# A change to a kernel

A Trainium2 kernel in raw Bass. Each change is traced through the code before it is run; then its result is given, and at the end why.

## The inputs

From the reference program:

~~~python
kernel_name = 'mk_seq_preln_d1_jaxref_r2_f092b4'
_drawn_inputs = setup_inputs
def setup_inputs(seed: int=0):
    np.random.seed(seed)
    _w = jnp.asarray
    def _L0_attn_setup():
        import jax, jax.numpy as jnp
        import numpy as np
        import math
        B, L, D, N = (8, 2048, 512, 16)
        key = jax.random.key(seed)
        k1, k2, k3, k4, k5, k6 = jax.random.split(key, 6)
        return {'x': jax.random.normal(k1, (B, L, D), dtype=jnp.float32), 'delta': jax.random.normal(k2, (D, N, 1), dtype=jnp.float32), 'alpha': jax.random.normal(k3, (D, N, 1), dtype=jnp.float32), 'beta': jax.random.normal(k4, (D, N, 1), dtype=jnp.float32), 'gamma': jax.random.normal(k5, (D, N), dtype=jnp.float32), 'omega': jax.random.normal(k6, (D,), dtype=jnp.float32)}
    _L0_attn_in = _L0_attn_setup()
    def _L0_ffn_setup():
        import jax, jax.numpy as jnp
        import numpy as np
        SL, BS, HS = (1024, 4, 512)
        FF = 2048
        E, RANK, TOPK = (8, 64, 2)
        key = jax.random.key(seed)
        ks = jax.random.split(key, 7)
        s = 0.02
        return {'x': jax.random.normal(ks[0], (SL, BS, HS), jnp.float32), 'expert_weights': jax.random.uniform(ks[1], (SL * BS, TOPK), jnp.float32), 'expert_indices': jax.random.randint(ks[2], (SL * BS, TOPK), 0, E).astype(jnp.int32), 'w1_A': jax.random.normal(ks[3], (E * RANK, HS), jnp.float32) * s, 'w1_B': jax.random.normal(ks[4], (E * RANK, FF), jnp.float32) * s, 'w2_A': jax.random.normal(ks[5], (E * RANK, FF), jnp.float32) * s, 'w2_B': jax.random.normal(ks[6], (E * RANK, HS), jnp.float32) * s}
    _L0_ffn_in = _L0_ffn_setup()
    _d = {'L0_attn_x': _L0_attn_in['x'], 'L0_attn_delta': _L0_attn_in['delta'], 'L0_attn_alpha': _L0_attn_in['alpha'], 'L0_attn_beta': _L0_attn_in['beta'], 'L0_attn_gamma': _L0_attn_in['gamma'], 'L0_attn_omega': _L0_attn_in['omega'], 'L0_ffn_expert_weights': _L0_ffn_in['expert_weights'], 'L0_ffn_expert_indices': _L0_ffn_in['expert_indices'], 'L0_ffn_w1_A': _L0_ffn_in['w1_A'], 'L0_ffn_w1_B': _L0_ffn_in['w1_B'], 'L0_ffn_w2_A': _L0_ffn_in['w2_A'], 'L0_ffn_w2_B': _L0_ffn_in['w2_B']}
    _x0 = _d['L0_attn_x']
    _d['L0_attn_x'] = jax.random.normal(jax.random.fold_in(jax.random.key(seed), 1), (8, 4096, 512), dtype=_x0.dtype)
    del _x0
    return _d
def setup_inputs(seed=0):
    import zlib
    import numpy as np
    out = dict(_drawn_inputs(seed))
    spreads = {}
    factors = {'L0_ffn_expert_weights': 8.0,
     'L0_ffn_w1_A': 8.0,
     'L0_ffn_w1_B': 8.0,
     'L0_ffn_w2_A': 8.0,
     'L0_ffn_w2_B': 8.0}
    for name, (base, spread) in spreads.items():
        noise = np.random.default_rng([zlib.crc32(name.encode()), seed]).standard_normal(out[name].shape)
        drawn = base * np.exp(spread * noise) if base else spread * noise
        out[name] = jnp.asarray(drawn.astype(out[name].dtype))
    for name, factor in factors.items():
        out[name] = (out[name] * factor).astype(out[name].dtype)
    return out
~~~

## The kernel

This version passes the check below. Parts that the changes do not touch are left out, as marked.

~~~python
from contextlib import ExitStack
import concourse.bass as bass
from concourse import mybir
F32 = mybir.dt.float32
I32 = mybir.dt.int32
ALU = mybir.AluOpType
ACT = mybir.ActivationFunctionType
AX_X = mybir.AxisListType.X
P = 128
FAR = 1e36
TINY = 1e-30
EPS = 1e-5
def wait(eng, sem, value):
    if isinstance(value, int) and value <= 0:
        return
    eng.wait_ge(sem, value)
def now(eng, *values):
    for v in values:
        if not isinstance(v, int):
            eng.compute_val(v)
# ... lines 21 to 24 left out
def build(nc, x, delta, alpha, beta, gamma, omega, ew, ei, w1a, w1b, w2a, w2b, out, ei_experts=8):
    B, L, D = x.shape
    N = gamma.shape[1]
    CH = L // P
    HB = P // CH
    NH = B // HB
    DG = D // P
    R = B * CH
    UC = P // N
    NU = D // UC
    UT = P // UC
    KD = 2 * UC
    NK = D // KD
    SB = KD // 2
# ... lines 39 to 45 stand in the diff
    LBUF = 4
    NL = P // LR
# ... lines 48 to 53 stand in the diff
    E = ei_experts
    RANK = w1a.shape[0] // E
    T = ei.shape[0]
    TK = ei.shape[1]
    FF = w1b.shape[1]
    ER = E * RANK
    KC = D // P
    FC = FF // P
    TT = T // P
    QT = 2 * P
# ... lines 64 to 68 left out
    assert T == L and PIECES % 4 == 0
    assert TK * TT == 2 * NK and TT * 4 == P
# ... lines 71 to 77 stand in the diff
        def sb(name, shape, dt=F32):
            return ctx.enter_context(nc.sbuf_tensor(name, shape, dt))
        def sem(name):
            return ctx.enter_context(nc.semaphore(name))
        taps_d = nc.dram_tensor("taps_d", [NK, SB, P + ZR, 2], F32).ap()
        decay_d = nc.dram_tensor("decay_d", [NK, P, N, KD], F32).ap()
# ... lines 84 to 92 stand in the diff
        half = sb("half", [P, 2])
        carry = sb("carry", [P, 2, (UC + 1) * P])
        chunk_s = sb("chunk_s", [P, 2, P])
        shift_s = sb("shift_s", [P, 2, HB, CH])
        state = sb("state", [P, 2, P])
# ... lines 98 to 102 left out
        ident = sb("ident", [P, P])
        own = sb("own", [P, UC])
        back = sb("back", [P, P])
        decay = sb("decay", [P, 4, P])
# ... lines 107 to 113 stand in the diff
        turned_taps = cen_row[0:SB // 2, 8 * P:16 * P].rearrange("p (h k i d) -> p h k i d", h=2, k=2, d=2)
        zero = xn_row[:, D + 2 * NQ * E:D + 2 * NQ * E + 4 * ZR].rearrange("p (a z) -> p a z", a=2)
        o = D + 2 * NQ * E + 4 * ZR
# ... lines 117 to 131 left out
        o += E * D
        ring2 = xb_all[:, o:o + LR2 * D].rearrange("p (k d) -> p k d", k=LR2)
        o += LR2 * D
        stats2 = xb_all[:, o:o + 6 * P].rearrange("p (r f) -> p r f", f=6)
# ... lines 136 to 146 stand in the diff
        w1as = dk[:].rearrange("p h m -> p (h m)").rearrange("p (c h r) -> p c h r", c=KC, h=2)
        route_a = carry[:].rearrange("p k c -> p (k c)")[:, 4 * D:4 * D + QT]
        route_o = carry[:].rearrange("p k c -> p (k c)")[:, 0:4 * D].rearrange("p (k h d) -> p k h d", k=2, h=2)
        route_y = chunk_s[:].rearrange("p k r -> p (k r)")
# ... lines 151 to 190 left out
        ps = ctx.enter_context(nc.psum_tensor("ps", [P, 8, 512], F32))
# ... lines 192 to 201 left out
        s_dk = sem("s_dk")
# ... lines 203 to 208 left out
        s_dv = sem("s_dv")
        s_std = sem("s_std")
# ... lines 211 to 217 stand in the diff
        s_tr = sem("s_tr")
        s_sh = sem("s_sh")
        s_ca = sem("s_ca")
        s_st = sem("s_st")
        s_pe = sem("s_pe")
        s_ev = sem("s_ev")
        s_out = sem("s_out")
        s_first = sem("s_first")
        s_outa = sem("s_outa")
# ... lines 227 to 241 left out
        s_wz = sem("s_wz")
# ... lines 243 to 258 left out
        s_yt = sem("s_yt")
        s_wo = sem("s_wo")
# ... lines 261 to 267 stand in the diff
        def tile_half(i):
            return (i // BT) % 2
        xb_row = xb[:].rearrange("p h a b -> p (h a) b")
        def unit_view(eng, i, k):
            row = tile_half(i) * P
            col = (i % BT) * KD + k * UC
            if not isinstance(i, int):
                row, col = eng.snap(row), eng.snap(col)
            return xb_row[:, bass.ds(row, P), bass.ds(col, UC)]
# ... lines 277 to 311 left out
        def over_blocks(eng, g, step):
            step(g * NK, True, False)
            with eng.Fori(g * NK + 1, (g + 1) * NK - 1) as i:
                step(i, False, False)
            step((g + 1) * NK - 1, False, True)
        def tiles_in(i, g):
            return (i // BT) * 16 * PIECES + g * 16 * (TT - PIECES)
        @block.gpsimd
        def _(pool):
            n = 0
            def const(ins):
                nonlocal n
                n += 1
                ins.then_inc(s_const, 1)
                pool.wait_ge(s_const, n)
# ... lines 327 to 331 left out
            const(pool.affine_select(out=own[:], in_=own[:], compare_op=ALU.is_ge, fill=0.0,
                                     base=0, pattern=[[-N, UC]], channel_multiplier=1))
            const(pool.affine_select(out=own[:], in_=own[:], compare_op=ALU.is_ge, fill=0.0,
                                     base=N - 1, pattern=[[N, UC]], channel_multiplier=-1))
            const(pool.iota(back[:], pattern=[[-1, P]], base=P - 1, channel_multiplier=0,
# ... lines 337 to 343 stand in the diff
            const(pool.tensor_scalar(half[:], half[:], -FAR, FAR, ALU.mult, ALU.add))
            cv = far[:, 0:CR].rearrange("p (j t) -> p j t", j=2)
            const(pool.iota(cv, pattern=[[0, 2], [1, P]], base=1, channel_multiplier=0,
# ... lines 347 to 367 left out
            def keep(q):
                for k in range(LBUF):
# ... lines 370 to 376 left out
                    pool.tensor_copy(xb_row[:, bass.ds(at, LR), :], loadbuf[:, k, :, 0:P]).then_inc(s_keep, 1)
# ... lines 378 to 385 left out
            def send(i, k):
# ... lines 387 to 391 left out
                pool.tensor_copy(stage_p[:, k:k + 1], pos_col[:, bass.ds(col, 1)]).then_inc(s_stg, 1)
                pool.tensor_copy(stage_r[:, k, :], row_col[:, bass.ds(at, 2)]).then_inc(s_stg, 1)
# ... lines 394 to 397 left out
                    bounds_check=SL - 1, oob_is_err=False).then_inc(s_scat[k], 16)
            def place_decays(i):
# ... lines 400 to 407 stand in the diff
            def scatter(q, k):
                at = q * 2 if isinstance(q, int) else pool.snap(q * 2)
                for h in range(2):
                    wait(pool, s_s[2 * (1 - k) + h], 16 * ((q + 1) // 2))
                pool.tensor_copy(pick_s[:, 2 * k:2 * k + 2], slot_s[:, bass.ds(at, 2)]).then_inc(s_pk, 1)
                hold(pool, s_pk, q + 1, s_const)
                for h in range(2):
                    hold(pool, s_ys, 2 * q + h + 1, s_const)
                    pool.indirect_dma_start(
                        out=o_tok, out_offset=bass.IndirectOffsetOnAxis(ap=pick_s[:, 2 * k + h:2 * k + h + 1], axis=0),
                        in_=route_o[:, k, h, :], in_offset=None,
                        bounds_check=B * L - 1, oob_is_err=True, compute_op=ALU.add).then_inc(s_s[2 * k + h], 16)
            def centres(g):
                def centre(i, first, final):
                    for k in range(2):
                        u = 2 * i + k
                        wait(pool, s_x, tiles_in(i, g))
# ... lines 425 to 437 left out
            def gather(q, k):
# ... lines 439 to 442 left out
                pool.tensor_copy(pick_g[:, 2 * k:2 * k + 2], slot_g[:, bass.ds(at, 2)]).then_inc(s_pg, 1)
                hold(pool, s_pg, q + 1, s_const)
                for h in range(2):
                    pool.indirect_dma_start(
                        out=tok_x[:, k, h, :], out_offset=None, in_=y_d,
                        in_offset=bass.IndirectOffsetOnAxis(ap=pick_g[:, 2 * k + h:2 * k + h + 1], axis=0),
                        bounds_check=T, oob_is_err=False).then_inc(s_g[2 * k + h], 16)
# ... lines 450 to 454 left out
            def stage_down(q, e, b):
                col = pool.snap(e * RANK)
                wait(pool, s_dn, 4 * (q - 1) + b + 1)
                dst = w2as.rearrange("p (h f) r -> p h f r", h=2)[:, :, 2 * b:2 * b + 2, :]
                src = w2at[:, :, bass.ds(col, RANK)].rearrange("p (h f) r -> p h f r", h=2)[:, :, 2 * b:2 * b + 2, :]
                pool.tensor_copy(dst, src).then_inc(s_w2, 1)
            def tile(q, k, first, rows):
                if is_in(q, NQ - 2):
                    gather(q + 2, k)
                if is_in(q, NQ - 1):
                    e = expert(pool, q + 1)
                    stage_up(q + 1, e)
# ... lines 467 to 484 stand in the diff
            e = expert(pool, 0)
            pool.wait_ge(s_wc, KC)
            stage_up(0, e)
            pool.wait_ge(s_wc, KC + FC)
# ... lines 489 to 491 left out
            pool.wait_ge(s_wz, 1)
# ... lines 493 to 496 left out
        def _(sp):
            def piece(g, t, j, per=PR):
                v = (t % 2) * P + j * per, g * P + j * per, (t % DG) * P
                return [a if isinstance(a, int) else sp.snap(a) for a in v]
            def load_tile(g, t, pieces, stored=None, per=PR):
# ... lines 502 to 523 stand in the diff
            sp.dma_start(idx[:], ei.rearrange("(p j) k -> p j k", p=P)).then_inc(s_idx, 16)
            sp.dma_start(wgt[:], ew.rearrange("(p j) k -> p j k", p=P)).then_inc(s_idx, 16)
# ... lines 526 to 528 left out
            sp.dma_start(om[0:SB // 2], omega.rearrange("(u s d) -> s u d", d=2, s=SB // 2)).then_inc(s_om, 16)
            with sp.Fori(1, NL // LBUF) as q:
                for k in range(LBUF):
                    at = sp.snap(q * (LBUF * LR) + k * LR)
                    read = (q - 1) * LBUF + k + 1
                    now(sp, read)
                    wait(sp, s_free, read)
                    wait(sp, s_keep, read)
                    sp.dma_start(loadbuf[:, k], x_rows[:, bass.ds(at, LR), :])\
                        .then_inc(s_load[k], 16)
            sp.wait_ge(s_const, NCONST)
            sp.dma_start(slot_d.rearrange("(c p) w -> c p w", p=P), slot_init).then_inc(s_slot0, 16)
            sp.dma_start(y_d[T:T + 1].rearrange("a (p z) -> (a p) z", z=4 * ZR),
                         zero[0:D // (4 * ZR)].rearrange("p a z -> p (a z)")).then_inc(s_yz, 16)
# ... lines 543 to 546 left out
            for k in range(2):
                sp.wait_ge(s_tapd[k], 16 * (NK // 2))
            sp.wait_ge(s_dec, 16 * NK)
            def load_weights(i):
# ... lines 551 to 591 stand in the diff
                t0 = g * DG
                tile(g, t0, True, False)
                with sp.Fori(t0 + 1, t0 + DG - 1) as t:
                    tile(g, t, False, False)
                tile(g, t0 + DG - 1, False, True)
            tiles(0)
# ... lines 598 to 617 stand in the diff
                    up_load(1, 1)
            assert w2at_end <= PIECES // 2 * PR * P
            sp.wait_ge(s_outb, 16 * (PIECES // 2))
            w2b_rows = w2b.rearrange("(e r) d -> r e d", r=RANK)
# ... lines 622 to 628 stand in the diff
            sp.wait_ge(s_wt, KC + FC)
            load_tile(1, DG, [0, 1], per=P // TT)
            with sp.Fori(1, TT // 2) as p:
# ... lines 632 to 634 left out
            with sp.Fori(TT // 2, (NQ - 1) // 2) as p:
                for k in range(2):
                    up_load(p * 2 + k, k)
# ... lines 638 to 655 stand in the diff
            act.activation(par[:, 4, :], par[:, 0, :], ACT.Sigmoid).then_inc(s_prep, 1)
            act.activation(par[:, 5, :], par[:, 1, :], ACT.Sigmoid).then_inc(s_prep, 1)
# ... lines 658 to 669 left out
            def decays_out(i, h):
                ii = i if isinstance(i, int) else act.snap(i)
                dst = decay_d[bass.ds(ii, 1)].rearrange("k s n d -> s k (n d)")
                src = decays[:, bass.ds(ii, 1)].rearrange("p k n d -> p k (n d)")
                wait(act, s_cp, i + 1)
                act.dma_start(dst, src).then_inc(s_dec, 16)
                act.dma_start(taps_d[bass.ds(ii, 1), :, 0:P, :].rearrange("z (k s) i d -> s (z k) (i d)", k=2),
                              turned_taps[:, h].rearrange("p k i d -> p k (i d)")).then_inc(s_tapd[h], 16)
            def table_out(i, h):
# ... lines 679 to 683 left out
                for k in range(2):
                    act.activation(turned_taps[:, h, k].rearrange("p i d -> p d i"),
                                   ps[0:SB // 2, 4 * h, 2 * k * P:2 * (k + 1) * P].rearrange("p (d i) -> p d i", d=2),
                                   ACT.Copy)
# ... lines 688 to 694 stand in the diff
            def deviations(g):
                act.wait_ge(s_dv, (g + 1) * DV_STATS - 1)
                act.activation(rstd[:, g * P:(g + 1) * P], var[:, g * P:(g + 1) * P], ACT.Sqrt,
# ... lines 698 to 712 stand in the diff
                    col = 2 * (i % NK) + k
                    if not isinstance(i, int):
                        col = act.snap(col)
# ... lines 716 to 732 stand in the diff
                    act.wait_ge(s_wt, c + 1)
                    act.activation(dst, ps[:, turn_bank(c), :], ACT.Copy).then_inc(s_wc, 1)
            weights_out(0, KC)
            def turned(q):
# ... lines 737 to 750 left out
            def tile(q, k, first, rows):
                for b in range(4):
# ... lines 753 to 757 left out
                    if rows and b in (1, 2):
                        if isinstance(q, int) and q == 1 and b == 1:
                            act.wait_ge(s_outb, 16 * (PIECES // 2))
                        for i in range(2 * b - 2, 2 * b):
                            load2((q - 1) * LR2 + i, i)
                if is_in(q, NQ - 1):
# ... lines 764 to 784 stand in the diff
                    for r in range(LR):
                        at = q * (LBUF * LR) + k * LR + r
                        if not isinstance(q, int):
                            at = dve.snap(at)
                        ins = dve.bn_stats(stats1[:, bass.ds(at, 1), :].rearrange("p a b -> p (a b)"),
                                           loadbuf[:, k, r, :])
                    ins.then_inc(s_free, 1)
# ... lines 792 to 800 left out
            def statistics(g, st_of):
                n = g * DV_STATS
                def chain(ins):
                    nonlocal n
                    n += 1
                    ins.then_inc(s_dv, 1)
# ... lines 807 to 823 left out
            dve.tensor_scalar(par[:, 6, :], par[:, 6, :], -1.0, 1.0, ALU.mult, ALU.add).then_inc(s_prep, 1)
# ... lines 825 to 828 left out
            dve.tensor_scalar(par[:, 3, :], par[:, 3, :], (1.0 / N) ** 0.5, None, ALU.mult).then_inc(s_prep, 1)
# ... lines 830 to 832 left out
            dve.wait_ge(s_tr, 1)
            dve.tensor_copy(rate[:], ps[:, 2, 0:NU]).then_inc(s_prep, 1)
            dve.tensor_copy(coef[:], ps[:, 2, NU:2 * NU]).then_inc(s_prep, 1)
            dve.wait_ge(s_const, NCONST)
            def routing():
                n = 0
                def rt(ins):
                    nonlocal n
                    n += 1
                    ins.then_inc(s_rt, 1)
# ... lines 843 to 896 left out
            row_stats_rest()
# ... lines 898 to 930 stand in the diff
            dve.tensor_copy(slot_w[:], ps[:, 4, NSC:2 * NSC]).then_inc(s_sf, 1)
            dve.wait_ge(s_sf, 4)
            def token_stats(q, k):
                for h in range(2):
                    wait(dve, s_g[2 * k + h], 16 * (q // 2 + 1))
                    dve.bn_stats(tstat[:, k, h, :], tok_x[:, k, h, :]).then_inc(s_ch, 1)
# ... lines 937 to 947 left out
            def rank_in_half(q):
                wait(dve, s_a, q + 1)
                dve.tensor_copy(route_a, ps[:, 5, 0:QT]).then_inc(s_at, 1)
            def rank_out(q):
                wait(dve, s_dn, 4 * (q + 1))
                dve.tensor_copy(route_y, ps[:, 4, 0:QT]).then_inc(s_yt, 1)
# ... lines 954 to 988 left out
        def _(pe):
            pe.wait_ge(s_prep, 9)
            pe.wait_ge(s_const, NCONST)
            pe.transpose(ps[:, 2, 0:NU], par[:, 7, :], ident[0:NU, 0:NU])
            pe.transpose(ps[:, 2, NU:2 * NU], par[:, 4, :], ident[0:NU, 0:NU]).then_inc(s_tr, 1)
            pe.wait_ge(s_rt, 13)
            pe.matmul(ps[:, 3, 0:E], tri, small[:, 0, :], start=True, stop=True)
            pe.matmul(ps[:, 3, E:2 * E], ones, small[:, 0, :], start=True, stop=True).then_inc(s_rp, 1)
            pe.wait_ge(s_om, 16)
            def table(i, h):
                wait(pe, s_cp, i - 1)
                for k in range(2):
# ... lines 1001 to 1007 left out
                    pe.matmul(o[:, :, P - 1], ident[:, 0:SB // 2],
                              om[:, bass.ds(col, 1), :].rearrange("p u d -> p (u d)"),
                              start=False, stop=True, skip_group_check=True)
                    ins = pe.transpose(ps[:, 4 * h + 1, k * P:(k + 1) * P], decay[:, 2 * h + k, :], ident[:])
# ... lines 1012 to 1061 stand in the diff
                    wait(pe, s_wc, c - 3)
                    for m in range(KC):
                        src = load1a[:, m, c * P:(c + 1) * P] if c < KC \
                            else load2a[:, m, (c - KC) * P:(c - KC + 1) * P]
                        ins = pe.transpose(ps[:, turn_bank(c), m * P:(m + 1) * P], src, ident[:])
                    ins.then_inc(s_wt, 1)
# ... lines 1068 to 1070 left out
            pe.transpose(ps[:, 4, NSC:2 * NSC], slots_l[:, :, 1], ident[0:NSC, 0:NSC]).then_inc(s_sf, 1)
            turn_weights(KC, KC + FC)
            pe.wait_ge(s_wc, KC + FC)
            pe.wait_ge(s_sf, 4)
            def turn(q, k):
                wait(pe, s_tn, 2 * q + 2)
                wait(pe, s_ge, 4 * q - 1)
                for c in range(KC):
                    for h in range(2):
                        o = (c % 2) * QT + h * P
                        ins = pe.transpose(ps[:, c // 2, o:o + P], tok_x[:, k, h, c * P:(c + 1) * P], ident[:])
                    if c % 2 == 1:
                        ins.then_inc(s_tt, 1)
            def rank(q):
                wait(pe, s_w1, q + 1)
                wait(pe, s_at, q)
                for c in range(KC):
                    if c % 2 == 0:
                        wait(pe, s_xt, 2 * q + c // 2 + 1)
                    ins = pe.matmul(ps[:, 5, 0:QT], w1as[:, c].rearrange("p h r -> p (h r)"), tok_t[:, c, :],
                                    start=(c == 0), stop=(c == KC - 1))
                ins.then_inc(s_a, 1)
            def up(q, k, b):
# ... lines 1094 to 1097 left out
                for f in range(2):
                    for h in range(2):
                        half_rows = slice(h * RANK, (h + 1) * RANK)
                        c = 2 * b + f
                        ins = pe.matmul(ps[:, 2 * (b % 2) + h, f * QT:(f + 1) * QT],
                                        w1bs[half_rows, k, c * P:(c + 1) * P], route_a[half_rows, :],
                                        start=True, stop=True)
                ins.then_inc(s_up, 1)
            def down(q, b):
# ... lines 1107 to 1110 left out
                for f in range(2):
                    for h in range(2):
                        ins = pe.matmul(ps[h * RANK:(h + 1) * RANK, 4, 0:QT], w2as[:, h * (FC // 2) + 2 * b + f, :],
                                        act_h[:, b % 2, 2 * h + f, :], start=(b == 0 and f == 0),
                                        stop=(b == 3 and f == 1), skip_group_check=True)
                ins.then_inc(s_dn, 1)
# ... lines 1117 to 1142 left out
            rank(0)
            over_tiles(pe, tile)
# ... lines 1145 to 1151 stand in the diff
        "L0_ffn_w2_B"]
def kernel(**inputs):
# ... lines 1154 to 1168 left out
~~~

## The check

Each version is built for the chip and then run in the instruction-level simulator with its race detector on. The run must end, and the outputs must be finite and agree with the reference within bounds. A version can fail by a data race, a semaphore race, a deadlock, NaN or inf, wrong values, a read of memory that it has not written, or a refusal by the build. The simulator fills memory that was never written with NaN and refuses most reads of bytes that still belong to an earlier tile.

## Change 1, to the kernel above

~~~diff
--- before.py
+++ after.py
@@ -39,7 +39,6 @@
     BT = UT // 2
     NT = NH * DG
     NB = NT * BT
-    NI = P + N
     QB = UC // 2
     CR = 2 * P
     LR = 4
@@ -48,6 +47,7 @@
     LR2 = 4
     PIECES = 16
     PR = P // PIECES
+    YP = CH // PR
     WL = 4
     ZR = P // 4
     assert UC == 8 and NH == 2 and HB * NH == B and NL % LBUF == 0
@@ -71,7 +71,7 @@
     assert NQ % 2 == 1 and NQ >= TT + 3 and T + SL <= HB * L and LR2 * TT == P and NSC <= P
     assert T <= L and ER == D and RANK == 64 and TK == 2 and TT % 2 == 0 and FC % 4 == 0
     x_rows = x.rearrange("b (c s) d -> s (b c) d", s=P)
-    o_rows = out.rearrange("b (c t) d -> (b c) t d", t=P)
+    o_rows = out.rearrange("b (c s) d -> s (b c) d", s=P)
     o_tok = out.rearrange("b l d -> (b l) d")
     ctx = ExitStack()
     with ctx:
@@ -84,9 +84,10 @@
         y_d = nc.dram_tensor("y_d", [T + 1, D], F32).ap()
         slot_d = nc.dram_tensor("slot_d", [SL, 2], F32).ap()
         xb = sb("xb", [P, 2, P, P])
-        wb = sb("wb", [P, 2, SB, NI, 2])
+        wb = sb("wb", [P, 2, SB, 2, P])
+        near = sb("near", [P, 2, SB, 3, N])
         dk = sb("dk", [P, 2, N * KD])
-        raw = sb("raw", [P, 2, UC, P])
+        wide = sb("wide", [P, 2 * UC * P])
         cen = sb("cen", [P, 2, UC, P])
         xn = sb("xn", [P, 2, UC, P])
         far = sb("far", [P, CR + P])
@@ -107,7 +108,6 @@
         own_coef = sb("own_coef", [P, 4, UC])
         om = sb("om", [P, NU, 2])
         eps = sb("eps", [P, 1])
-        raw_row = raw[:].rearrange("p k d r -> p (k d r)")
         cen_row = cen[:].rearrange("p k d r -> p (k d r)")
         xn_row = xn[:].rearrange("p k d r -> p (k d r)")
         par = cen_row[0:NU, 0:8 * P].rearrange("p (a b) -> p a b", a=8)
@@ -136,11 +136,10 @@
         assert o + 6 * P <= 2 * P * P
         wb_row = wb[:].rearrange("p h s m d -> p (h s m d)")
         w1at = wb_row[:, 0:KC * ER].rearrange("p (c r) -> p c r", c=KC)
-        o = KC * ER
-        tok_x = wb_row[:, o:o + 4 * D].rearrange("p (k h d) -> p k h d", k=2, h=2)
-        wb_used = o + 4 * D
-        assert wb_used <= 2 * SB * NI * 2
-        w1bs = raw_row.rearrange("p (k f) -> p k f", k=2)
+        assert KC * ER == SB * 2 * P and FF == SB * 2 * P
+        tok_x = wide[:].rearrange("p (k h d) -> p k h d", k=2, h=2)
+        taps_in = wide[:].rearrange("p (s m) -> p s m", s=SB)
+        w1bs = wb_row[:, KC * ER:].rearrange("p (k f) -> p k f", k=2)
         act_h = cen_row.rearrange("p (k f t) -> p k f t", k=2, t=QT)
         tok_t = xn_row[:, 0:KC * QT].rearrange("p (c t) -> p c t", c=KC)
         w2as = xn_row[:, KC * QT:KC * QT + FC * RANK].rearrange("p (f r) -> p f r", f=FC)
@@ -211,7 +210,7 @@
         s_x = sem("s_x")
         s_w = sem("s_w")
         s_cen = sem("s_cen")
-        s_raw = sem("s_raw")
+        s_rev = sem("s_rev")
         s_xn = sem("s_xn")
         s_loc = sem("s_loc")
         s_cs = sem("s_cs")
@@ -261,7 +260,7 @@
         s_ys = sem("s_ys")
         s_pk = sem("s_pk")
         s_s = [sem(f"s_s{k}") for k in range(4)]
-        NCONST = 29
+        NCONST = 30
         NROUTE = 47
         DV_STATS = 9
         block = ctx.enter_context(nc.Block())
@@ -337,7 +336,8 @@
                             allow_small_or_imprecise_dtypes=True))
             const(pool.memset(zero, 0.0))
             const(pool.memset(eps[:], EPS))
-            const(pool.memset(wb[:], 0.0))
+            const(pool.memset(wide[:], 0.0))
+            const(pool.memset(near[:], 0.0))
             const(pool.tensor_tensor(half[:], own[:, 0:2], own[:, 2:4], ALU.add))
             const(pool.tensor_tensor(half[:], half[:], own[:, 4:6], ALU.add))
             const(pool.tensor_tensor(half[:], half[:], own[:, 6:8], ALU.add))
@@ -400,8 +400,8 @@
                 h = i % 2
                 if not isinstance(i, int):
                     h = pool.snap(h)
-                dst = wb[:, bass.ds(h, 1)].rearrange("p h s m d -> p (h s) m d")[:, :, 0:N, :]
-                src = dk[:, bass.ds(h, 1)].rearrange("p h (n s d) -> p (h s) n d", s=SB, d=2)
+                dst = near[:, bass.ds(h, 1)].rearrange("p h s z n -> p (h s) z n")[:, :, 0:3:2, :]
+                src = dk[:, bass.ds(h, 1)].rearrange("p h (n s d) -> p (h s) d n", s=SB, d=2)
                 wait(pool, s_loc, 2 * (i - 1))
                 wait(pool, s_dk, 16 * (i + 1))
                 pool.tensor_copy(dst, src).then_inc(s_wd, 1)
@@ -467,18 +467,18 @@
                     stage_down(q + 1, e, 0)
                 else:
                     pool.wait_ge(s_a, NQ)
-                    pool.memset(wb_row[:, 0:wb_used], 0.0).then_inc(s_wz, 1)
+                    pool.memset(wide[:], 0.0).then_inc(s_wz, 1)
                 if not first:
                     if isinstance(q, int) and q == 1:
                         pool.wait_ge(s_copy, 64)
-                        pool.wait_ge(s_outa, 16 * (PIECES // 2))
+                        pool.wait_ge(s_outa, 16 * (PIECES // 2 - YP))
                         pool.wait_ge(s_outb, 16 * (PIECES // 2))
                     scatter(q - 1, 1 - k)
                 if is_in(q, NQ - 1):
                     for b in range(1, 4):
                         stage_down(q + 1, e, b)
             pool.wait_ge(s_sf, 4)
-            pool.wait_ge(s_first, 16 * PIECES * (DG - 1) + 32)
+            pool.wait_ge(s_first, 16 * YP * DG)
             pool.wait_ge(s_yz, 16)
             gather(0, 0)
             gather(1, 1)
@@ -502,22 +502,29 @@
                 for j in pieces:
                     r0, row, d0 = piece(g, t, j, per)
                     if stored is not None:
-                        wait(sp, s_out, stored + 16 * (j + 1))
-                        if g == 0:
-                            wait(sp, s_first, stored + 16 * (j + 1))
+                        y_done, o_done = stored(j)
+                        wait(sp, s_first, y_done)
+                        wait(sp, s_out, o_done)
                     sp.dma_start(xb_row[:, bass.ds(r0, per), :], x_rows[:, bass.ds(row, per), bass.ds(d0, P)])\
                       .then_inc(s_x, 16)
-            y_rows = y_d[0:T].rearrange("(c t) d -> c t d", t=P)
+            y_rows = y_d[0:T].rearrange("(c s) d -> s c d", s=P)
+            def stored(g, t):
+                def until(j):
+                    if g == 1:
+                        return 0, 16 * (PIECES - YP) * (DG - 1) + 16 * PIECES * (t - DG) + 16 * (j + 1)
+                    if j < YP:
+                        return 16 * YP * t + 16 * (j + 1), 0
+                    return 0, 16 * (PIECES - YP) * t + 16 * (j + 1 - YP)
+                return until
             def store_tile(g, t, pieces):
                 for j in pieces:
-                    r0, _, d0 = piece(g, t, j)
-                    a = 0
-                    if g == 0:
-                        a = CH
+                    r0, row, d0 = piece(g, t, j)
+                    if g == 0 and j < YP:
                         sp.dma_start(y_rows[:, j * PR:(j + 1) * PR, bass.ds(d0, P)],
-                                     xb_row[0:CH, bass.ds(r0, PR), :]).then_inc(s_first, 16)
-                    sp.dma_start(o_rows[g * P + a:(g + 1) * P, j * PR:(j + 1) * PR, bass.ds(d0, P)],
-                                 xb_row[a:, bass.ds(r0, PR), :]).then_inc(s_out, 16)
+                                     xb_row[:, bass.ds(r0, PR), :]).then_inc(s_first, 16)
+                    else:
+                        sp.dma_start(o_rows[:, bass.ds(row, PR), bass.ds(d0, P)],
+                                     xb_row[:, bass.ds(r0, PR), :]).then_inc(s_out, 16)
             for j, a in enumerate((delta, alpha, beta)):
                 sp.dma_start(par[:, j, :], a.rearrange("(u d) n o -> u (d n o)", d=UC)).then_inc(s_par, 16)
             sp.dma_start(par[:, 3, :], gamma.rearrange("(u d) n -> u (d n)", d=UC)).then_inc(s_par, 16)
@@ -551,41 +558,40 @@
                 kb, h = i % NK, i % 2
                 if not isinstance(i, int):
                     kb, h = sp.snap(kb), sp.snap(h)
-                dst = wb[:, bass.ds(h, 1)].rearrange("p h s m d -> p (h s) (m d)")
                 row = taps_d[bass.ds(kb, 1)].rearrange("k s i d -> k (s i d)")
                 dec = decay_d[bass.ds(kb, 1)].rearrange("k s n d -> (k s) (n d)")
-                loads, read, placed = 16 * WL * i, 2 * (i - 1), i - 1
-                near = 16 * i
-                now(sp, loads, read, placed, near)
+                loads, turned, placed = 16 * WL * i, 2 * i, i - 1
+                kept = 16 * i
+                now(sp, loads, turned, placed, kept)
                 wait(sp, s_w, loads)
-                wait(sp, s_loc, read)
+                wait(sp, s_rev, turned)
                 for s0 in range(0, P, P // 4):
                     reach = P - s0
                     src = bass.AP(row.tensor, row.offset + s0 * 2,
                                   [[2, P // 4], [2 * (P + ZR), SB], [1, 2 * reach]])
-                    sp.dma_start(dst[s0:s0 + P // 4, :, 2 * N:2 * (N + reach)], src).then_inc(s_w, 16)
+                    sp.dma_start(taps_in[s0:s0 + P // 4, :, 0:2 * reach], src).then_inc(s_w, 16)
                 wait(sp, s_wd, placed)
-                wait(sp, s_dk, near)
+                wait(sp, s_dk, kept)
                 sp.dma_start(dk[:, bass.ds(h, 1)].rearrange("p h m -> p (h m)"), dec).then_inc(s_dk, 16)
             weights = [(load1a, w1a.rearrange("(m p) d -> p m d", p=P))]
             weights += [(load2a[:, m, :], w2a[m * P:(m + 1) * P, :]) for m in range(KC)]
             def tile(g, t, first, final):
                 for b in range(BT):
-                    if not (first and g == 1 and b < 2):
+                    if not (first and g == 1 and b < 1):
                         load_weights(t * BT + b)
                     if b == 1 and not first:
-                        wait(sp, s_ev, 2 * UT * t)
+                        wait(sp, s_ev, UT * t)
                     for j in range(2 * PIECES * (b - 1) // (BT - 1), 2 * PIECES * b // (BT - 1)):
                         if first and 0 <= j < PIECES:
                             load_tile(g, t + 1, [j])
                         elif not first and 0 <= j < PIECES:
                             store_tile(g, t - 1, [j])
                         elif PIECES <= j < 2 * PIECES and not first and not final:
-                            load_tile(g, t + 1, [j - PIECES], 16 * PIECES * (t - 1 - g))
+                            load_tile(g, t + 1, [j - PIECES], stored(g, t - 1))
                     if final and g == 0 and 4 <= b < 4 + len(weights):
                         if b == 4:
-                            sp.wait_ge(s_out, 16 * PIECES * t)
-                            sp.wait_ge(s_first, 16 * PIECES * t)
+                            sp.wait_ge(s_out, 16 * (PIECES - YP) * t)
+                            sp.wait_ge(s_first, 16 * YP * t)
                         for dst, src in weights[2 * (b - 4):2 * (b - 3)]:
                             sp.dma_start(dst, src).then_inc(s_wl, 16)
             def tiles(g):
@@ -598,20 +604,17 @@
             for k in range(2):
                 sp.wait_ge(s_scat[k], 16 * NK)
             sp.dma_start(slots_l[:], slot_d.rearrange("(c p) w -> c p w", p=P)).then_inc(s_slots, 16)
-            sp.wait_ge(s_ev, 2 * UT * DG)
-            r0, d0 = ((DG - 1) % 2) * P, (DG - 1) * P
-            for j in range(2):
-                sp.dma_start(y_rows[:, j * (P // 2):(j + 1) * (P // 2), d0:d0 + P],
-                             xb_row[0:CH, r0 + j * (P // 2):r0 + (j + 1) * (P // 2), :]).then_inc(s_first, 16)
+            sp.wait_ge(s_ev, UT * DG)
+            store_tile(0, DG - 1, range(YP))
             def up_load(q, k):
                 row = sp.snap(expert(sp, q) * RANK)
                 wait(sp, s_up, 4 * (q - 1))
                 for h in range(2):
                     sp.dma_start(w1bs[h * RANK:(h + 1) * RANK, k, :],
                                  w1b[bass.ds(row, RANK), h * (FF // 2):(h + 1) * (FF // 2)]).then_inc(s_wu[k], 16)
-            for j in range(PIECES):
-                sp.dma_start(o_rows[CH:P, j * PR:(j + 1) * PR, d0:d0 + P],
-                             xb_row[CH:P, r0 + j * PR:r0 + (j + 1) * PR, :])\
+            r0, d0 = ((DG - 1) % 2) * P, (DG - 1) * P
+            for j in range(YP, PIECES):
+                sp.dma_start(o_rows[:, j * PR:(j + 1) * PR, d0:d0 + P], xb_row[:, r0 + j * PR:r0 + (j + 1) * PR, :])\
                   .then_inc(s_outa if j < PIECES // 2 else s_outb, 16)
                 if j == PIECES // 2 - 1:
                     up_load(0, 0)
@@ -622,7 +625,7 @@
             for h in range(2):
                 sp.dma_start(w2bd[h * RANK:(h + 1) * RANK].rearrange("p (e d) -> p e d", e=E), w2b_rows)\
                   .then_inc(s_w2b, 16)
-            sp.wait_ge(s_first, 16 * PIECES * (DG - 1) + 32)
+            sp.wait_ge(s_first, 16 * YP * DG)
             for j in range(4):
                 rows = slice(j * (T // 4), (j + 1) * (T // 4))
                 sp.dma_start(o_tok[rows, :], y_d[rows, :]).then_inc(s_copy, 16)
@@ -638,18 +641,17 @@
             up_load(NQ - 1, 0)
             sp.wait_ge(s_wz, 1)
             load_weights(NK)
-            load_weights(NK + 1)
             sp.wait_ge(s_dv, 2 * DV_STATS)
             sp.wait_ge(s_wo, 2 * NQ)
             tiles(1)
-            sp.wait_ge(s_ev, 2 * UT * NT)
+            sp.wait_ge(s_ev, UT * NT)
             store_tile(1, NT - 1, range(PIECES))
             for k in range(2):
                 for h in range(2):
                     sp.wait_ge(s_s[2 * k + h], 16 * ((NQ + 1 - k) // 2))
             sp.wait_ge(s_copy, 64)
-            sp.wait_ge(s_outa, 16 * (PIECES // 2))
-            sp.wait_ge(s_out, 16 * PIECES * (NT - 1))
+            sp.wait_ge(s_outa, 16 * (PIECES // 2 - YP))
+            sp.wait_ge(s_out, 16 * (PIECES - YP) * (DG - 1) + 16 * PIECES * DG)
         @block.scalar
         def _(act):
             act.wait_ge(s_par, 64)
@@ -688,7 +690,7 @@
                     dst = decays[:, bass.ds(ii, 1), :, k * UC:(k + 1) * UC].rearrange("p k n d -> p (k n) d")
                     ins = act.activation(dst.rearrange("p n d -> p d n"),
                                          ps[:, 4 * h + 1, k * P:(k + 1) * P]
-                                         .rearrange("p (d n) -> p d n", d=UC)[:, :, ::-1], ACT.Copy)
+                                         .rearrange("p (d n) -> p d n", d=UC), ACT.Copy)
                 ins.then_inc(s_cp, 1)
             act.wait_ge(s_const, NCONST)
             in_pairs(act, NK, table, table_out, lag=1)
@@ -698,15 +700,6 @@
                                bias=eps[:, 0:1]).then_inc(s_std, 1)
             decays_out(NK - 1, 1)
             deviations(0)
-            def evacuate(i, k):
-                u = 2 * i + k
-                view = unit_view(act, i, k)
-                for h in range(2):
-                    wait(act, s_pe, QB * u + 2 * h + 2)
-                    act.activation(view[:, :, 4 * h:4 * h + 4].rearrange("p t (b d) -> p b d t", d=2),
-                                   ps[:, QB * k + 2 * h:QB * k + 2 * h + 2, 0:2 * NI]
-                                   .rearrange("p b (d t) -> p b d t", t=NI)[:, :, :, 0:P],
-                                   ACT.Copy).then_inc(s_ev, 1)
             def steps(i, first, final):
                 for k in range(2):
                     u = 2 * i + k
@@ -716,17 +709,30 @@
                     wait(act, s_pe, QB * (u - 1))
                     act.activation(carry[:, k, 0:CR + P], far[:], ACT.Exp, scale=rate[:, bass.ds(col, 1)])\
                        .then_inc(s_ca, 1)
-                    if not (first and k == 0):
-                        evacuate(i if k == 1 else i - 1, 1 - k)
-                    wait(act, s_tr, u + 2)
+                    wait(act, s_cs, u + 1)
                     wait(act, s_st, u - 1)
                     act.activation(shift_s[:, k, :, 1:CH],
-                                   ps[:, QB * k, 2 * NI:2 * NI + P]
+                                   ps[:, QB * k, 2 * P:3 * P]
                                    .rearrange("p (b c) -> p b c", b=HB)[:, :, 0:CH - 1],
                                    ACT.Copy, scale=coef[:, bass.ds(col, 1)]).then_inc(s_sh, 1)
+                    if not final:
+                        reverse(i + 1, k)
+            def reverse(i, k):
+                h = i % 2
+                if not isinstance(i, int):
+                    h = act.snap(h)
+                pairs = slice(k * QB, (k + 1) * QB)
+                dst = wb[:, bass.ds(h, 1)].rearrange("p h s d m -> p (h s) d m")[:, pairs]
+                src = taps_in[:, pairs].rearrange("p s (m d) -> p s d m", d=2)[:, :, :, ::-1]
+                wait(act, s_w, 16 * WL * (i + 1))
+                wait(act, s_loc, 2 * (i - 1))
+                act.activation(dst, src, ACT.Copy).then_inc(s_rev, 1)
+            def reversed_first(g):
+                for k in range(2):
+                    reverse(g * NK, k)
             act.wait_ge(s_rt, NROUTE)
+            reversed_first(0)
             over_blocks(act, 0, steps)
-            evacuate(NK - 1, 1)
             def weights_out(c0, c1):
                 for c in range(c0, c1):
                     dst = w1at[:, c, :] if c < KC else w2at[:, c - KC, :]
@@ -764,21 +770,21 @@
                     turned(q + 1)
                 if is_in(q, NQ - 2):
                     deviation(q + 2, k)
-            act.wait_ge(s_outa, 16 * (PIECES // 2))
+            act.wait_ge(s_outa, 16 * (PIECES // 2 - YP))
             weights_out(KC, KC + FC // 2)
             deviation(0, 0)
             weights_out(KC + FC // 2, KC + FC)
             turned(0)
             deviation(1, 1)
             over_tiles(act, tile, lambda: deviations(1))
+            reversed_first(1)
             for k in range(2):
                 for h in range(2):
                     act.wait_ge(s_s[2 * k + h], 16 * ((NQ + 1 - k) // 2))
             over_blocks(act, 1, steps)
-            evacuate(NB - 1, 1)
         @block.vector
         def _(dve):
-            stats1 = raw_row[:, 0:6 * P].rearrange("p (r f) -> p r f", f=6)
+            stats1 = wb_row[:, KC * ER:KC * ER + 6 * P].rearrange("p (r f) -> p r f", f=6)
             def row_stats(q):
                 for k in range(LBUF):
                     wait(dve, s_load[k], 16 * (q + 1))
@@ -898,33 +904,37 @@
             statistics(0, stats1)
             def stage(g, i, k):
                 u = 2 * i + k
-                wait(dve, s_x, tiles_in(i, g))
                 wait(dve, s_loc, u - 1)
-                dve.tensor_copy(raw[:, k].rearrange("p d r -> p r d"), unit_view(dve, i, k)).then_inc(s_raw, 1)
                 wait(dve, s_cen, u + 1)
                 dve.tensor_tensor(xn[:, k], cen[:, k],
                                   rstd[:, g * P:(g + 1) * P][:, None, :].to_broadcast([P, UC, P]),
                                   ALU.mult).then_inc(s_xn, 1)
+            def add(i, k):
+                u = 2 * i + k
+                view = unit_view(dve, i, k)
+                wait(dve, s_pe, QB * (u + 1))
+                dve.tensor_tensor(view.rearrange("p r (b d) -> p b d r", d=2),
+                                  view.rearrange("p r (b d) -> p b d r", d=2),
+                                  ps[:, QB * k:QB * k + QB, 0:2 * P].rearrange("p b (d r) -> p b d r", d=2),
+                                  ALU.add).then_inc(s_ev, 1)
             def steps(g, i, first, final):
                 for k in range(2):
                     u = 2 * i + k
                     if not (final and k == 1):
                         stage(g, i if k == 0 else i + 1, 1 - k)
-                    wait(dve, s_loc, u + 1)
-                    wait(dve, s_tr, u)
-                    dst = chunk_s[:, k, :].rearrange("p (d n) -> p d n", n=N)
-                    src = ps[:, QB * k:QB * k + QB, 0:2 * NI].rearrange("p a (d m) -> p a d m", m=NI)[:, :, :, P:]
-                    dve.tensor_copy(dst.rearrange("p (a d) n -> p a d n", d=2), src).then_inc(s_cs, 1)
                     wait(dve, s_sh, u + 1)
                     wait(dve, s_ca, u + 1)
                     wait(dve, s_pe, QB * (u - 1))
                     dve.tensor_tensor_scan(state[:, k, :], carry[:, k, CR:CR + P],
                                            shift_s[:, k].rearrange("p b c -> p (b c)"), 0.0,
                                            ALU.mult, ALU.add).then_inc(s_st, 1)
+                    if not (first and k == 0):
+                        add(i if k == 1 else i - 1, 1 - k)
+                if final:
+                    add(i, 1)
             dve.wait_ge(s_keep, NL)
             stage(0, 0, 0)
             over_blocks(dve, 0, lambda i, first, final: steps(0, i, first, final))
-            dve.wait_ge(s_pe, QB * UT * DG)
             dve.wait_ge(s_sf, 1)
             dve.tensor_copy(slot_s[:], ps[:, 4, 0:NSC]).then_inc(s_sf, 1)
             dve.tensor_scalar(slot_g[:], ps[:, 4, 0:NSC], float(T), None, ALU.min).then_inc(s_sf, 1)
@@ -1012,50 +1022,54 @@
                 ins.then_inc(s_tap, 1)
             in_pairs(pe, NK, table)
             pe.wait_ge(s_cp, NK)
-            def local(i, k):
+            def chunk(i, k, h):
                 u = 2 * i + k
                 wait(pe, s_xn, u + 1)
-                wait(pe, s_raw, u + 1)
                 if k == 0:
-                    wait(pe, s_w, 16 * WL * (i + 1))
                     wait(pe, s_wd, i + 1)
-                h = i % 2
-                if not isinstance(i, int):
-                    h = pe.snap(h)
-                w = wb[:, bass.ds(h, 1)].rearrange("p h s m d -> p (h s) m d")
+                wait(pe, s_ev, u - 1)
+                for d in range(2):
+                    for b in range(QB):
+                        ins = pe.matmul(ps[b * 2 * N:(b + 1) * 2 * N, QB * k, 2 * P:3 * P],
+                                        near[:, h, k * QB + b, d:d + 2, :].rearrange("p z n -> p (z n)"),
+                                        xn[:, k, 2 * b + d, :], start=(d == 0), stop=(d == 1),
+                                        skip_group_check=True)
+                ins.then_inc(s_cs, 1)
+            def local(i, k, h):
+                wait(pe, s_rev, 2 * i + k + 1)
                 for b in range(QB):
-                    wait(pe, s_ev, 2 * (u - 2) + b // 2 + 1)
                     for d in range(2):
-                        o = ps[:, QB * k + b, NI * d:NI * (d + 1)]
-                        pe.matmul(o[:, 0:P], raw[:, k, 2 * b + d, :], ident[:], start=(d == 0), stop=False,
-                                  is_transpose=True, skip_group_check=True)
-                    for d in range(2):
-                        o = ps[:, QB * k + b, NI * d:NI * (d + 1)]
-                        ins = pe.matmul(o[:, ::-1], xn[:, k, 2 * b + d, :], w[:, k * QB + b, :, d],
-                                        start=False, stop=(d == 1), skip_group_check=True)
+                        ins = pe.matmul(ps[:, QB * k + b, d * P:(d + 1) * P], wb[:, h, k * QB + b, d, :],
+                                        xn[:, k, 2 * b + d, :], start=(b > 0 and d == 0), stop=False,
+                                        skip_group_check=True)
                 ins.then_inc(s_loc, 1)
             def between(i, k):
                 u = 2 * i + k
                 wait(pe, s_st, u + 1)
-                for b in range(QB):
-                    o = ps[:, QB * k + b, 0:2 * NI].rearrange("p (d m) -> p d m", m=NI)[:, :, 0:P]
-                    rows = slice(b * 2 * N, (b + 1) * 2 * N)
-                    pe.matmul(o, state[rows, k, :], carry[rows, k, 0:CR].rearrange("p (d t) -> p d t", t=P),
-                              start=False, stop=True, skip_group_check=True).then_inc(s_pe, 1)
-            def steps(i, first, final):
+                for d in range(2):
+                    for b in range(QB):
+                        rows = slice(b * 2 * N, (b + 1) * 2 * N)
+                        ins = pe.matmul(ps[:, QB * k + b, d * P:(d + 1) * P], carry[rows, k, d * P:(d + 1) * P],
+                                        state[rows, k, :], start=False, stop=True, skip_group_check=True)
+                        if d == 1:
+                            ins.then_inc(s_pe, 1)
+            def steps(i, h, first):
                 for k in range(2):
-                    u = 2 * i + k
                     if isinstance(i, int) and i == NK and k == 1:
                         pe.wait_ge(s_ys, 2 * NQ)
-                    local(i, k)
+                    chunk(i, k, h)
                     if not (first and k == 0):
                         between(i if k == 1 else i - 1, 1 - k)
-                    wait(pe, s_cs, u + 1)
-                    pe.matmul(ps[:, QB * k, 2 * NI:2 * NI + P], chunk_s[:, k, :], ident[:], start=False, stop=True,
-                              is_transpose=True, skip_group_check=True).then_inc(s_tr, 1)
-            over_blocks(pe, 0, steps)
+                    local(i, k, h)
+            def over_halves(g):
+                steps(g * NK, 0, True)
+                with pe.Fori(g * NK // 2, (g + 1) * NK // 2 - 1) as p:
+                    steps(p * 2 + 1, 1, False)
+                    steps(p * 2 + 2, 0, False)
+                steps((g + 1) * NK - 1, 1, False)
+            over_halves(0)
             between(NK - 1, 1)
-            pe.wait_ge(s_ev, 2 * UT * DG)
+            pe.wait_ge(s_ev, UT * DG)
             pe.wait_ge(s_wl, 16 * (1 + KC))
             def turn_weights(c0, c1):
                 for c in range(c0, c1):
@@ -1145,7 +1159,7 @@
             col = pe.snap(expert(pe, NQ - 1) * D)
             for h in range(2):
                 widen(NQ - 1, h, col)
-            over_blocks(pe, 1, steps)
+            over_halves(1)
             between(NB - 1, 1)
 _INS = ["L0_attn_x", "L0_attn_delta", "L0_attn_alpha", "L0_attn_beta", "L0_attn_gamma", "L0_attn_omega",
         "L0_ffn_expert_weights", "L0_ffn_expert_indices", "L0_ffn_w1_A", "L0_ffn_w1_B", "L0_ffn_w2_A",
~~~

### Trace

1. Hunks in order.
- Sizes: `NI` goes, `YP = CH // PR` = 32/8 = 4. `o_rows` becomes s-major.
- Buffers: `wb` becomes [P,2,8,2,128]; `near` is new; `wide` replaces `raw`. `tok_x` moves to `wide`, `w1bs` to the second half of `wb`, and `stats1` there too. `s_raw` goes, `s_rev` comes, `NCONST` = 30.
- Pool: memsets of `wide` and `near`; `place_decays` targets `near`; new `s_first`/`s_outa` counts.
- SP: new store split, `taps_in` loads, new waits.
- ACT: `evacuate` removed, `reverse` added, the decay flip dropped, and the shift waits on `s_cs`.
- DVE: the raw copy and chunk copy removed, `add` in place on `xb`.
- PE: `chunk`, `local`, `between` rewritten, `over_halves`.

2. Constants: NK=32, UT=16, BT=8, QB=4, DG=4, NT=8, SB=8, N=16. One extra memset makes 29+1 = 30. SBUF per partition: `wb` 4608 to 4096 floats, `near` +768, `wide` equals the old `raw` at 2048. Net is +256 floats, 1 KiB. The total cannot be formed from the printed lines.

3. Is the Toeplitz product right? The load puts tap index s+m at `taps_in[s, m]`. `reverse` places m=127-t at t, giving index s+127-t, lag t-s. For t<s the index passes 127: it falls in the zero tail of `taps_d`, or beyond `reach` in the memset part of `wide`. The output is [t, row], matching `xb` with s on partitions. Omega sits at index P-1, lag 0. Values hold.

4. Decays: formerly the product was written through `o[:, ::-1]` and the table was flipped by `[:, :, ::-1]`; both flips go. `near[..., d:d+2, :]` is [decay0, 0] for d=0 and [0, decay1] for d=1, since slots 0 and 2 are filled by `0:3:2` and slot 1 stays zero. The output rows b*32 + d*16 + n match `carry` and `state`.

5. Are the written bits right? `chunk` has start=True at d=0 in each of four quadrants of bank QB*k, clearing the whole bank. `local` with b=0 has start=False and columns 0:256 are clear, so it overwrites. For b>0 the d=0 start clears the bank and d=1 overwrites its own columns. The chunk result in 256:384 keeps its data. Accumulation in `between` is then onto set bits. `between` changes row tile with b, but each b has its own bank. This closes.

6. Reuse of banks: `chunk(u)` waits `s_ev >= u-1`, which is `add(u-2)` done. For u=2 that is 1. `add(u)` waits `s_pe >= 4(u+1)`, and `between` increments four times a unit on d==1. These balance.

7. Deadlock? For u=0: xn(0), chunk, `s_cs`=1, shift, scan; chunk(1), then between(0) on `s_st`=1; DVE adds 0 after scan(1). `add(u-1)` needs between(u-1), issued after chunk(u), which of the adds needs only add(u-2). `reverse(i+1,k)` waits `s_loc >= 2i`, reached by locals through i-1. SP's taps load i waits `s_rev >= 2i`, supplied at ACT step i-2. The last trip has i=31: `over_halves(0)` runs 0, pairs 1..30, then 31; group 1 runs 32, 33..62, 63. No cycle appears.

8. Stores: tiles 0..2 give 12 `s_out` increments and 4 `s_first` increments each, and the tail gives the last 4 to `s_first` = 16*4*4. `s_outa` gets j=4..7, 64 = 16*(8-4). The final `s_out` wait is 16*12*3 + 16*16*4, matching tiles 0..2 and 4..7. Reload of tile t+1 uses `stored(g, t-1)`; at g=1, t=5, j=0 it is 576+16. Rows 0..31 of group 0 are batch 0, hence `y_d`.

9. Overlays: the memset of `wide` follows `s_a >= NQ`, and `load_weights(NK)` follows `s_wz`. `reversed_first(1)` writes half 0, the old `w1at`, after that load. `reverse(33)` comes after the `s_s` waits. `stats1` is consumed before xn(0), while `reverse(1)` needs chunk(0), hence xn(0). `wide` is refilled by `gather(0)` only after all of `s_first`, hence after all units.

10. In-place `add`: its operands are one PSUM and one SBUF input in fp32. The centre of the same unit precedes xn, chunk and `s_pe`, so the pool's read is ordered before the write.

11. What else shares bank QB*k? ACT's shift reads `ps[:, QB * k, 2 * P:3 * P]` after `wait(act, s_cs, u + 1)`. `s_cs` is raised at the end of `chunk(u)`. PE then issues `between(u-1)` in the other four banks, and `local(u)`, whose b=0 matmuls write bank QB*k, columns 0:256, all partitions. Does a wait hold `local(u)` behind the shift?
- `local` waits only `s_rev >= u+1`. `reverse(i,k)` was issued after shift(u-2), or in `reversed_first` before any shift of its group. It does not cover shift(u).
- `between(u-1)` waits `s_st >= u`, which covers scan(u-1), hence shift(u-1) only.
- `s_sh` reaches PE through `s_ev >= u` in `chunk(u+1)` or through `s_st >= u+1` in `between(u)`, both after `local(u)`.

12. First trip: u=0, bank 0. PE finishes chunk(0), `s_cs`=1 releases ACT, and PE, with no `between`, needs only `s_rev >= 1` from `reversed_first(0)`. That precedes the shift in ACT's own stream. PE writes bank 0 while ACT reads bank 0, quadrants 0-3. Middle trip u=17: local(17) writes bank 4 after `s_rev >= 18` and `s_st >= 17`; shift(17) reads bank 4 after `s_cs >= 18`; unordered. u=63 is the same.

13. Do disjoint columns excuse it? By the Trainium skill's PSUM page, a TensorE write and a ScalarE read on one bank and quadrant collide even at disjoint columns, and must be guarded by bank. Before the change, the next PE write to that bank after `s_tr` was `between(u)`, behind `s_st`. Moving `local` after `chunk` lost that order.

14. Ranking: arithmetic, counts and overlays close. The unordered pair of step 11 exists in every unit, starting at the first. The forecast is a data race by PSUM bank conflict; the remaining doubt is whether the detector judges disjoint columns of one bank.

Verdict before the run: it fails with a data race (chance of passing: 30 in 100).

### Result

The version failed with a data race.

~~~text
PsumBankConflict: PSUM bank conflict (core 0): Activation READ(ps) and the earlier PE WRITE(ps) both use PSUM bank 0, partitions 0-31, and nothing orders them: the earlier instruction is PE instruction #270 and engine Activation is only synchronized with PE instructions through #268.
Prior Instruction I-5771 :  PE Matmult out=[dt.float32@ps_set+128:[[4096, 128], [1, 128]]] in=[dt.float32@xn_set+128:[[2048, 128], [1, 128]], dt.float32@wb_set+128:[[4096, 128], [1, 128]]] start_tensor_calc=False stop_tensor_calc=False tile_size=(128, 128) tile_position=(0, 0) 
Current Instruction I-3813 : ACT Activation wait:S[s_cs]>=1 out=[dt.float32@shift_s_set+1:[[256, 128], [32, 4], [1, 31]]] in=[dt.float32@ps_set+256:[[4096, 128], [32, 4], [1, 31]], 0, dt.float32@coef_set:[[64, 128], [1, 1]], 0] func=ActivationFunctionType.Copy  update:S[s_sh]++1
~~~

## Trying a fix

Steps 11 and 12 found it. PE #270, output `ps_set+128`, is the b=0, d=1 matmul of `local(0)`; ACT I-3813 is the shift of unit 0, ordered only through #268. The missing order is `local(u)` behind `s_sh` of unit u.

~~~diff
--- before.py
+++ after.py
@@ -1038,4 +1038,5 @@
             def local(i, k, h):
                 wait(pe, s_rev, 2 * i + k + 1)
+                wait(pe, s_sh, 2 * i + k + 1)
                 for b in range(QB):
                     for d in range(2):
~~~

Each unit raises `s_sh` once, so the new wait orders shift(u) before every `local(u)` write, in both groups. Shift(u) needs chunk(u), scan(u-2) and `between(u-2)`, all issued before `local(u)`, so no cycle appears. The matching reverse follows an earlier shift. The remaining risk is a fault hidden behind this early stop, in the overlays, the store counts or left-out lines. Chance of passing: 75 in 100.

The patched version passed the check.

The run confirms that `wait(pe, s_sh, 2 * i + k + 1)` ends the conflict; nothing was run on a chip. It cures the fault: b=0 comes first, so the wait must precede it. It gives up overlap of the shift with b=1 to 3, whose banks the shift does not read; running b=0 last, with the wait just before it, would keep it. The forecast's "The matching reverse follows an earlier shift" fails for units 0 and 1: `reversed_first(0)` precedes every shift.

## Why change 1 failed

The Trainium skill's PSUM page decides the case: a TensorE write and a ScalarE read must be ordered by bank and quadrant, not by address. Before the change, `local` preceded the `s_tr` matmul. The next write to that bank was `between`, behind `wait(pe, s_st, u + 1)`, and the scan itself waits on `s_sh`.

On a chip. By the same page, such an overlap raises `PSUM_COLLISION`, even at disjoint columns, and colliding readers mostly get wrong data.

The trace in hindsight. The forecast was right. Step 11 decided it by asking what holds `local(u)` behind the shift; steps 12 and 13 gave the first trip and the bank rule, and all three hold.

The result settles step 14's doubt: the checker does object to disjoint columns of one bank. Step 2 left the space total open because it depends on left-out lines, and the zero tail of `taps_d` in step 3 was assumed from lines not printed. Both are consistent with the patched version passing.

To carry over. When a change moves matmuls after the semaphore that releases another engine's PSUM read, check that the next PE write to the same bank and quadrant waits for that read to finish, even where the columns are disjoint.
